# Filling of the expert slot buffer moved from the projection phase's GpSimd queue to the scan phase's sync queue, with the projection loop on GpSimd rolled up to match

A Trainium2 kernel in raw Bass, reviewed for correctness before it was run.

## The reference

~~~python
import numpy as np
import jax
import jax.numpy as jnp
def _softmax(x, axis=-1):
    return jax.nn.softmax(x, axis=axis)
def _gelu(x):
    return jax.nn.gelu(x, approximate=True)
def _silu(x):
    return jax.nn.silu(x)
def _sigmoid(x):
    return jax.nn.sigmoid(x)
def _layernorm(x, axis=-1, eps=1e-05):
    m = jnp.mean(x, axis=axis, keepdims=True)
    v = jnp.var(x, axis=axis, keepdims=True)
    return (x - m) / jnp.sqrt(v + eps)
def _scatter_add(tgt, idx, src, axis=0):
    return tgt.at[idx].add(src)
def _segment_sum(src, seg, n):
    return jax.ops.segment_sum(src, seg, n)
kernel_name = 'mk_seq_postln_d2_jaxref_r4_781a82'
def setup_inputs(seed: int=0):
    np.random.seed(seed)
    _w = jnp.asarray
    def _L0_attn_setup():
        import jax, jax.numpy as jnp
        import numpy as np
        from jax import lax
        DIM, D_STATE, D_CONV, NUM_HEADS, EXPAND = (256, 128, 4, 1, 2)
        D_INNER = EXPAND * DIM
        BATCH, SEQ = (4, 1024)
        def _silu(v):
            return v * jax.nn.sigmoid(v)
        key = jax.random.key(seed)
        ks = jax.random.split(key, 7)
        s = 0.02
        return {'x': jax.random.normal(ks[0], (BATCH, SEQ, DIM), jnp.float32), 'in_proj_w': jax.random.normal(ks[1], (2 * D_INNER, DIM), jnp.float32) * s, 'conv_w': jax.random.normal(ks[2], (D_INNER, 1, D_CONV), jnp.float32) * s, 'conv_b': jnp.zeros((D_INNER,), jnp.float32), 'x_proj_w': jax.random.normal(ks[3], (2 * D_STATE + NUM_HEADS, D_INNER), jnp.float32) * s, 'dt_proj_w': jax.random.normal(ks[4], (D_INNER, NUM_HEADS), jnp.float32) * s, 'dt_proj_b': jnp.zeros((D_INNER,), jnp.float32), 'A_log': jnp.tile(jnp.log(jnp.arange(1, D_STATE + 1, dtype=jnp.float32)), (NUM_HEADS, 1)), 'norm_w': jnp.ones((D_INNER,), jnp.float32), 'out_proj_w': jax.random.normal(ks[5], (DIM, D_INNER), jnp.float32) * s}
    _L0_attn_in = _L0_attn_setup()
    def _L0_ffn_setup():
        import jax, jax.numpy as jnp
        import numpy as np
        D_IN, D_HID = (256, 1024)
        def _ternary(key, shape):
            return jax.random.randint(key, shape, -1, 2).astype(jnp.float32)
        def _tlin(x, w, s):
            return jnp.einsum('bsi,oi->bso', x, w) * s
        key = jax.random.key(seed)
        ks = jax.random.split(key, 12)
        inv = lambda fan: 1.0 / np.sqrt(fan).astype(np.float32)
        return {'x': jax.random.normal(ks[0], (4, 512, D_IN), dtype=jnp.float32), 'w1_w': _ternary(ks[1], (D_HID, D_IN)), 'w1_s': jax.random.uniform(ks[2], (D_HID,), dtype=jnp.float32) * inv(D_IN), 'w2_w': _ternary(ks[3], (D_HID, D_IN)), 'w2_s': jax.random.uniform(ks[4], (D_HID,), dtype=jnp.float32) * inv(D_IN), 'h1_w': _ternary(ks[5], (D_HID, D_HID)), 'h1_s': jax.random.uniform(ks[6], (D_HID,), dtype=jnp.float32) * inv(D_HID), 'h2_w': _ternary(ks[7], (D_HID, D_HID)), 'h2_s': jax.random.uniform(ks[8], (D_HID,), dtype=jnp.float32) * inv(D_HID), 'w3_w': _ternary(ks[9], (D_IN, D_HID)), 'w3_s': jax.random.uniform(ks[10], (D_IN,), dtype=jnp.float32) * inv(D_HID)}
    _L0_ffn_in = _L0_ffn_setup()
    def _L1_attn_setup():
        import jax, jax.numpy as jnp
        import numpy as np
        FP32_EPS = 1.1920929e-07
        def rms_norm(x):
            return x * jax.lax.rsqrt(jnp.mean(x * x, axis=-1, keepdims=True) + FP32_EPS)
        key = jax.random.key(seed)
        k1, k2, k3, k4 = jax.random.split(key, 4)
        n_embd, n_qkv = (256, 256)
        B, T = (4, 2048)
        def casted_init(k, out_f, in_f):
            s = 3.0 ** 0.5 * in_f ** (-0.5)
            return jax.random.uniform(k, (out_f, in_f), jnp.float32, -s, s)
        return {'x': jax.random.normal(k1, (B, T, n_embd), jnp.float32), 'w_qkv': casted_init(k2, 3 * n_qkv, n_embd), 'w_swiglu': casted_init(k3, 2 * n_embd, n_qkv), 'w_out': casted_init(k4, n_embd, n_embd)}
    _L1_attn_in = _L1_attn_setup()
    def _L1_ffn_setup():
        import jax, jax.numpy as jnp
        import numpy as np
        E = 8
        K = 2
        D = 256
        key = jax.random.key(seed)
        k0, k1, k2, k3 = jax.random.split(key, 4)
        x = jax.random.normal(k0, (2, 512, D), dtype=jnp.float32)
        gate_w = jax.random.normal(k1, (D, E), dtype=jnp.float32) * 0.02
        fc_w = jax.random.normal(k2, (E, D, 4 * D), dtype=jnp.float32) * 0.02
        proj_w = jax.random.normal(k3, (E, 4 * D, D), dtype=jnp.float32) * 0.02
        return {'x': x, 'gate_w': gate_w, 'fc_w': fc_w, 'proj_w': proj_w}
    _L1_ffn_in = _L1_ffn_setup()
    _d = {'L0_attn_x': _L0_attn_in['x'], 'L0_attn_in_proj_w': _L0_attn_in['in_proj_w'], 'L0_attn_conv_w': _L0_attn_in['conv_w'], 'L0_attn_conv_b': _L0_attn_in['conv_b'], 'L0_attn_x_proj_w': _L0_attn_in['x_proj_w'], 'L0_attn_dt_proj_w': _L0_attn_in['dt_proj_w'], 'L0_attn_dt_proj_b': _L0_attn_in['dt_proj_b'], 'L0_attn_A_log': _L0_attn_in['A_log'], 'L0_attn_norm_w': _L0_attn_in['norm_w'], 'L0_attn_out_proj_w': _L0_attn_in['out_proj_w'], 'L0_ffn_w1_w': _L0_ffn_in['w1_w'], 'L0_ffn_w1_s': _L0_ffn_in['w1_s'], 'L0_ffn_w2_w': _L0_ffn_in['w2_w'], 'L0_ffn_w2_s': _L0_ffn_in['w2_s'], 'L0_ffn_h1_w': _L0_ffn_in['h1_w'], 'L0_ffn_h1_s': _L0_ffn_in['h1_s'], 'L0_ffn_h2_w': _L0_ffn_in['h2_w'], 'L0_ffn_h2_s': _L0_ffn_in['h2_s'], 'L0_ffn_w3_w': _L0_ffn_in['w3_w'], 'L0_ffn_w3_s': _L0_ffn_in['w3_s'], 'L1_attn_w_qkv': _L1_attn_in['w_qkv'], 'L1_attn_w_swiglu': _L1_attn_in['w_swiglu'], 'L1_attn_w_out': _L1_attn_in['w_out'], 'L1_ffn_gate_w': _L1_ffn_in['gate_w'], 'L1_ffn_fc_w': _L1_ffn_in['fc_w'], 'L1_ffn_proj_w': _L1_ffn_in['proj_w']}
    _x0 = _d['L0_attn_x']
    _d['L0_attn_x'] = jax.random.normal(jax.random.fold_in(jax.random.key(seed), 1), (8, 512, 256), dtype=_x0.dtype)
    del _x0
    return _d
def reference(L0_attn_x, L0_attn_in_proj_w, L0_attn_conv_w, L0_attn_conv_b, L0_attn_x_proj_w, L0_attn_dt_proj_w, L0_attn_dt_proj_b, L0_attn_A_log, L0_attn_norm_w, L0_attn_out_proj_w, L0_ffn_w1_w, L0_ffn_w1_s, L0_ffn_w2_w, L0_ffn_w2_s, L0_ffn_h1_w, L0_ffn_h1_s, L0_ffn_h2_w, L0_ffn_h2_s, L0_ffn_w3_w, L0_ffn_w3_s, L1_attn_w_qkv, L1_attn_w_swiglu, L1_attn_w_out, L1_ffn_gate_w, L1_ffn_fc_w, L1_ffn_proj_w):
    def _L0_attn_ref(x, in_proj_w, conv_w, conv_b, x_proj_w, dt_proj_w, dt_proj_b, A_log, norm_w, out_proj_w):
        import jax, jax.numpy as jnp
        import numpy as np
        from jax import lax
        DIM, D_STATE, D_CONV, NUM_HEADS, EXPAND = (256, 128, 4, 1, 2)
        D_INNER = EXPAND * DIM
        BATCH, SEQ = (4, 1024)
        def _silu(v):
            return v * jax.nn.sigmoid(v)
        batch, seq, dim = x.shape
        d_inner = conv_w.shape[0]
        d_conv = conv_w.shape[2]
        num_heads, d_state = A_log.shape
        xz = jnp.einsum('btd,ed->bte', x, in_proj_w)
        x_inner, z = jnp.split(xz, 2, axis=-1)
        x_nch = jnp.transpose(x_inner, (0, 2, 1))
        x_conv = lax.conv_general_dilated(x_nch, conv_w, window_strides=(1,), padding=[(d_conv - 1, 0)], dimension_numbers=('NCH', 'OIH', 'NCH'), feature_group_count=d_inner)
        x_conv = jnp.transpose(x_conv, (0, 2, 1)) + conv_b
        x_conv = _silu(x_conv)
        x_dbl = jnp.einsum('btd,ed->bte', x_conv, x_proj_w)
        dt = x_dbl[..., :num_heads]
        Bm = x_dbl[..., num_heads:num_heads + d_state]
        Cm = x_dbl[..., num_heads + d_state:]
        dt = jax.nn.softplus(jnp.einsum('bth,dh->btd', dt, dt_proj_w) + dt_proj_b)
        A = -jnp.exp(A_log)
        A_mean = jnp.mean(A, axis=0)
        def step(h, inp):
            u_t, dt_t, B_t, C_t = inp
            dA = jnp.exp(dt_t[:, :, None] * A_mean)
            dB = dt_t[:, :, None] * B_t[:, None, :]
            h = dA * h + dB * u_t[:, :, None]
            y_t = jnp.einsum('bds,bs->bd', h, C_t)
            return (h, y_t)
        xs = (jnp.transpose(x_conv, (1, 0, 2)), jnp.transpose(dt, (1, 0, 2)), jnp.transpose(Bm, (1, 0, 2)), jnp.transpose(Cm, (1, 0, 2)))
        h0 = jnp.zeros((batch, d_inner, d_state), x.dtype)
        _, ys = lax.scan(step, h0, xs)
        y = jnp.transpose(ys, (1, 0, 2))
        eps = jnp.finfo(y.dtype).eps
        y = y * lax.rsqrt(jnp.mean(jnp.square(y), axis=-1, keepdims=True) + eps) * norm_w
        y = y * _silu(z)
        return jnp.einsum('btd,od->bto', y, out_proj_w)
    def _L0_ffn_ref(x, w1_w, w1_s, w2_w, w2_s, h1_w, h1_s, h2_w, h2_s, w3_w, w3_s):
        import jax, jax.numpy as jnp
        import numpy as np
        D_IN, D_HID = (256, 1024)
        def _ternary(key, shape):
            return jax.random.randint(key, shape, -1, 2).astype(jnp.float32)
        def _tlin(x, w, s):
            return jnp.einsum('bsi,oi->bso', x, w) * s
        h = jax.nn.silu(_tlin(x, w1_w, w1_s)) * _tlin(x, w2_w, w2_s)
        h = jax.nn.gelu(_tlin(h, h1_w, h1_s), approximate=False)
        h = jax.nn.gelu(_tlin(h, h2_w, h2_s), approximate=False)
        return _tlin(h, w3_w, w3_s)
    def _L1_attn_ref(x, w_qkv, w_swiglu, w_out):
        import jax, jax.numpy as jnp
        import numpy as np
        FP32_EPS = 1.1920929e-07
        def rms_norm(x):
            return x * jax.lax.rsqrt(jnp.mean(x * x, axis=-1, keepdims=True) + FP32_EPS)
        qkv = jnp.einsum('btd,ed->bte', rms_norm(x), w_qkv)
        q, k, v = jnp.split(qkv, 3, axis=-1)
        q = rms_norm(q)
        k = rms_norm(k)
        w = jnp.exp(k)
        kv = w * v
        w = jnp.cumsum(w, axis=1)
        kv = jnp.cumsum(kv, axis=1)
        y = kv / (w + 1e-06)
        y = jax.nn.sigmoid(q) * y
        uv = jnp.einsum('bte,fe->btf', y, w_swiglu)
        u, g = jnp.split(uv, 2, axis=-1)
        return x + jnp.einsum('btd,ed->bte', u * jax.nn.silu(g), w_out)
    def _L1_ffn_ref(x, gate_w, fc_w, proj_w):
        import jax, jax.numpy as jnp
        import numpy as np
        E = 8
        K = 2
        D = 256
        orig_shape = x.shape
        d = orig_shape[-1]
        xt = x.reshape(-1, d)
        gates = jax.nn.softmax(xt @ gate_w, axis=-1)
        top_v, top_i = jax.lax.top_k(gates, K)
        top_v = top_v / jnp.sum(top_v, axis=-1, keepdims=True)
        h = jnp.einsum('nd,edf->enf', xt, fc_w)
        h = jax.nn.gelu(h, approximate=False)
        eo = jnp.einsum('enf,efd->end', h, proj_w)
        eo_nt = jnp.swapaxes(eo, 0, 1)
        sel = jnp.take_along_axis(eo_nt, top_i[:, :, None], axis=1)
        out = jnp.sum(sel * top_v[:, :, None], axis=1)
        return out.reshape(orig_shape)
    x = L0_attn_x
    x = _layernorm(x + _L0_attn_ref(x, L0_attn_in_proj_w, L0_attn_conv_w, L0_attn_conv_b, L0_attn_x_proj_w, L0_attn_dt_proj_w, L0_attn_dt_proj_b, L0_attn_A_log, L0_attn_norm_w, L0_attn_out_proj_w), axis=-1)
    x = _layernorm(x + _L0_ffn_ref(x, L0_ffn_w1_w, L0_ffn_w1_s, L0_ffn_w2_w, L0_ffn_w2_s, L0_ffn_h1_w, L0_ffn_h1_s, L0_ffn_h2_w, L0_ffn_h2_s, L0_ffn_w3_w, L0_ffn_w3_s), axis=-1)
    x = _layernorm(x + _L1_attn_ref(x, L1_attn_w_qkv, L1_attn_w_swiglu, L1_attn_w_out), axis=-1)
    x = _layernorm(x + _L1_ffn_ref(x, L1_ffn_gate_w, L1_ffn_fc_w, L1_ffn_proj_w), axis=-1)
    return x
_drawn_inputs = setup_inputs
def setup_inputs(seed=0):
    import zlib
    import numpy as np
    out = dict(_drawn_inputs(seed))
    spreads = {'L0_attn_conv_b': (0.0, 0.1),
     'L0_attn_dt_proj_b': (0.0, 0.8),
     'L0_attn_norm_w': (1.0, 0.6)}
    factors = {'L0_attn_conv_w': 5.396,
     'L0_attn_dt_proj_w': 8.0,
     'L0_attn_A_log': 8.0,
     'L0_ffn_w1_w': 8.0,
     'L0_ffn_w1_s': 8.0,
     'L0_ffn_w2_w': 8.0,
     'L0_ffn_w2_s': 8.0,
     'L0_ffn_h1_w': 8.0,
     'L0_ffn_h1_s': 8.0,
     'L0_ffn_h2_w': 8.0,
     'L0_ffn_h2_s': 8.0,
     'L0_ffn_w3_w': 8.0,
     'L0_ffn_w3_s': 8.0,
     'L1_attn_w_qkv': 4.914,
     'L1_attn_w_swiglu': 3.786,
     'L1_attn_w_out': 3.838}
    for name, (base, spread) in spreads.items():
        noise = np.random.default_rng([zlib.crc32(name.encode()), seed]).standard_normal(out[name].shape)
        drawn = base * np.exp(spread * noise) if base else spread * noise
        out[name] = jnp.asarray(drawn.astype(out[name].dtype))
    for name, factor in factors.items():
        out[name] = (out[name] * factor).astype(out[name].dtype)
    return out
~~~

## The kernel before

This version passed the check below.

Parts that the change does not touch are left out, as marked.

~~~python
from contextlib import ExitStack
import concourse.bass as bass
from concourse import mybir
import numpy as np
F32 = mybir.dt.float32
BF16 = mybir.dt.bfloat16
U32 = mybir.dt.uint32
ALU = mybir.AluOpType
ACT = mybir.ActivationFunctionType
AX = mybir.AxisListType.X
P = 128
BATCH, SEQ, DIM = 8, 512, 256
INNER = 512
STATE = 128
TAPS = 4
HID = 1024
EXPERTS = 8
TT = SEQ // P
KD = DIM // P
KI = INNER // P
KH = HID // P
PARTS = 3
BLK = 32
BANK = 512
NORMS = 3
TILES = BATCH * TT
JOBS = 2 * BATCH + EXPERTS
RUN = JOBS - 1
LN_EPS = 1e-5
RMS_EPS = 1.1920929e-07
FIRST = 1
def hold(eng, passed):
    eng.sem_inc(passed, 1)
def project_phase(nc, bank, d, used):
    with ExitStack() as ctx:
        def sb(name, shape, dt=F32):
            return ctx.enter_context(nc.sbuf_tensor(name, shape, dt))
        counts = []
        def dma_sem(name):
            used.append(nc.alloc_semaphore(name))
            return used[-1]
        def sem(name):
            counts.append(dma_sem(name))
            return counts[-1]
        wx = sb("p_wx", [P, KD, INNER])
        wbc = sb("p_wbc", [P, KI, 2 * STATE + 1])
        cw = sb("p_cw", [P, KI, TAPS])
        cb = sb("p_cb", [P, KI])
        dtw = sb("p_dtw", [P, INNER])
        dtb = sb("p_dtb", [P, INNER])
        ident = sb("p_ident", [P, P])
        xT = sb("p_xT", [P, KD, SEQ])
        xpad = sb("p_xpad", [P, KI, SEQ + TAPS - 1])
        conv = sb("p_conv", [P, KI, SEQ])
        xc = sb("p_xc", [P, KI, SEQ])
        bc = sb("p_bc", [P, 2, SEQ])
        r = sb("p_r", [P, TT])
        pre = sb("p_pre", [P, TT, INNER])
        mag = sb("p_mag", [P, TT, INNER])
        one = sb("p_one", [P, TT, INNER])
        lnw = sb("p_lnw", [P, TT, INNER])
        val = sb("p_val", [P, 2, TT, INNER])
        rest = sb("p_rest", [P, 2, TT, INNER])
        part = sb("p_part", [P, 2, PARTS, TT, INNER], BF16)
        wx_in = dma_sem("p_wx_in")
        w_in = dma_sem("p_w_in")
        filled = dma_sem("p_filled")
        x_in = dma_sem("p_x_in")
        pad0 = sem("p_pad0")
        xi_ps = sem("p_xi_ps")
        xi_cp = sem("p_xi_cp")
        tap = sem("p_tap")
        xc_ok = sem("p_xc_ok")
        bc_ps = sem("p_bc_ps")
        bc_cp = sem("p_bc_cp")
        bc_free = sem("p_bc_free")
        part_free = sem("p_part_free")
        bc_out = dma_sem("p_bc_out")
        r_ps = sem("p_r_ps")
        r_cp = sem("p_r_cp")
        u_ps = sem("p_u_ps")
        pre_ok = sem("p_pre_ok")
        abs_ok = sem("p_abs_ok")
        exp_ok = sem("p_exp_ok")
        one_ok = sem("p_one_ok")
        ln_ok = sem("p_ln_ok")
        err_ok = sem("p_err_ok")
        log_ok = sem("p_log_ok")
        val_ok = sem("p_val_ok")
        hi_ok = sem("p_hi_ok")
        rest_ok = sem("p_rest_ok")
        mid_ok = sem("p_mid_ok")
        lo_ok = sem("p_lo_ok")
        part_out = dma_sem("p_part_out")
        U0 = 4
        block = ctx.enter_context(nc.Block())
        @block.sync
        def _(sp):
            for q in counts:
                sp.sem_inc(q, FIRST)
            for dst, src in ((wx, "wxT"), (cw, "conv_w"), (cb, "conv_b"), (wbc, "wbcT"),
                             (dtw, "dt_w"), (dtb, "dt_b"), (ident, "ident")):
                sp.dma_start(dst[:], d[src]).then_inc(wx_in if src == "wxT" else w_in, 16)
            with sp.Fori(0, BATCH) as s:
                for c in range(2):
                    sp.wait_ge(bc_cp, FIRST + s * 2 + c + 1)
                    sp.dma_start(d["BC"][s * 2 + c], bc[:, c]).then_inc(bc_out, 16)
                sp.wait_ge(bc_out, 16 * 2 * (s + 1))
                sp.sem_inc(bc_free, 1)
                for v in range(2):
                    for c, ok in enumerate((hi_ok, mid_ok, lo_ok)):
                        sp.wait_ge(ok, FIRST + s * 2 + v + 1)
                        hold(sp, pad0)
                        sp.dma_start(d["STEP_SEQ"][v, c, s], part[:, v, c]).then_inc(part_out, 16)
                sp.wait_ge(part_out, 16 * 2 * PARTS * (s + 1))
                sp.sem_inc(part_free, 1)
        @block.gpsimd
        def _(pool):
            pool.dma_start(xT[:], d["xT"][0]).then_inc(x_in, 16)
            def cut(s):
                for v in range(2):
                    pool.wait_ge(mid_ok, FIRST + (s - 1) * 2 + v + 1)
                    pool.wait_ge(hi_ok, FIRST + s * 2 + v + 1)
                    pool.tensor_tensor(rest[:, v], val[:, v], part[:, v, 0], ALU.subtract).then_inc(rest_ok, 1)
                for v in range(2):
                    pool.wait_ge(mid_ok, FIRST + s * 2 + v + 1)
                    pool.wait_ge(rest_ok, FIRST + s * 2 + v + 1)
                    pool.tensor_tensor(part[:, v, 2], rest[:, v], part[:, v, 1], ALU.subtract).then_inc(lo_ok, 1)
            def load(s):
                pool.wait_ge(xi_ps, FIRST + s * KI)
                pool.dma_start(xT[:], d["xT"][s]).then_inc(x_in, 16)
            load(1)
            load(2)
            cut(0)
            for i in range(JOBS * SEQ // (BATCH * SEQ)):
                pool.dma_start(d["SLOTS_FILL"][i], d["x_rows"]).then_inc(filled, 16)
            with pool.Fori(2, BATCH - 1) as s:
                load(s + 1)
                cut(s - 1)
            cut(BATCH - 2)
            cut(BATCH - 1)
            pool.wait_ge(filled, 16 * (JOBS * SEQ // (BATCH * SEQ)))
        @block.tensor
        def _(pe):
            pe.wait_ge(wx_in, 16)
            def inner(s):
                pe.wait_ge(x_in, 16 * (s + 1))
                pe.wait_ge(xi_cp, FIRST + s * KI)
                for e in range(KI):
                    for k in range(KD):
                        mm = pe.matmul(bank[:, e], wx[:, k, e * P:(e + 1) * P], xT[:, k],
                                       start=(k == 0), stop=(k == KD - 1))
                    mm.then_inc(xi_ps, 1)
            def products(s):
                pe.wait_ge(val_ok, FIRST + s * 2)
                pe.wait_ge(xc_ok, FIRST + (s + 1) * KI)
                for i in range(TT):
                    for k in range(KI):
                        mm = pe.matmul(bank[:, U0 + 2, i:i + 1], xc[:, k, i * P:(i + 1) * P], wbc[:, k, 0:1],
                                       start=(k == 0), stop=(k == KI - 1))
                mm.then_inc(r_ps, 1)
                for c in range(2):
                    for k in range(KI):
                        mm = pe.matmul(bank[:, U0 + c], wbc[:, k, 1 + c * STATE:1 + (c + 1) * STATE],
                                       xc[:, k], start=(k == 0), stop=(k == KI - 1))
                    mm.then_inc(bc_ps, 1)
                for i in (3, 2, 0, 1):
                    if i < 2:
                        pe.wait_ge(bc_cp, FIRST + s * 2 + i + 1)
                    if i == 2:
                        pe.wait_ge(r_cp, FIRST + s + 1)
                    for k in range(KI):
                        mm = pe.transpose(bank[:, U0 + i, k * P:(k + 1) * P], xc[:, k, i * P:(i + 1) * P],
                                          ident[:])
                mm.then_inc(u_ps, 1)
            inner(0)
            pe.wait_ge(w_in, 16 * 6)
            with pe.Fori(0, BATCH - 1) as s:
                inner(s + 1)
                products(s)
            products(BATCH - 1)
        @block.scalar
        def _(act):
            def inner(s):
                act.wait_ge(pad0, FIRST + 1)
                act.wait_ge(tap, FIRST + s * KI * TAPS)
                for e in range(KI):
                    act.wait_ge(xi_ps, FIRST + s * KI + e + 1)
                    act.activation(xpad[:, e, TAPS - 1:], bank[:, e], ACT.Copy).then_inc(xi_cp, 1)
            def silu(s):
                act.wait_ge(u_ps, FIRST + s)
                for e in range(KI):
                    act.wait_ge(tap, FIRST + (s * KI + e + 1) * TAPS)
                    act.activation(xc[:, e], conv[:, e], ACT.Silu).then_inc(xc_ok, 1)
            def b_and_c(s):
                act.wait_ge(bc_free, FIRST + s)
                for c in range(2):
                    act.wait_ge(bc_ps, FIRST + s * 2 + c + 1)
                    act.activation(bc[:, c], bank[:, U0 + c], ACT.Copy).then_inc(bc_cp, 1)
            def softplus(s):
                act.wait_ge(pre_ok, FIRST + (s + 1) * TT)
                act.wait_ge(log_ok, FIRST + s)
                act.activation(mag[:], pre[:], ACT.Abs).then_inc(abs_ok, 1)
                act.wait_ge(abs_ok, FIRST + s + 1)
                act.activation(mag[:], mag[:], ACT.Exp, scale=-1.0).then_inc(exp_ok, 1)
                act.wait_ge(one_ok, FIRST + s + 1)
                act.activation(lnw[:], one[:], ACT.Ln).then_inc(ln_ok, 1)
            def first_parts(s):
                act.wait_ge(part_free, FIRST + s)
                for v in range(2):
                    act.wait_ge(val_ok, FIRST + s * 2 + v + 1)
                    act.activation(part[:, v, 0], val[:, v], ACT.Copy).then_inc(hi_ok, 1)
# ... lines 213 to 218 left out
            b_and_c(0)
            with act.Fori(1, BATCH) as s:
                inner(s)
                softplus(s - 1)
# ... lines 223 to 230 left out
        def _(dve):
# ... lines 232 to 272 left out
                dve.wait_ge(u_ps, FIRST + s + 1)
                dve.tensor_tensor(val[:, 1], val[:, 0], bank[:, U0:], ALU.mult).then_inc(val_ok, 1)
            for e in range(KI):
                taps(0, e)
            column(0)
            argument(0)
            with dve.Fori(1, BATCH) as s:
                taps(s, 0)
                taps(s, 1)
                one_more(s - 1)
                taps(s, 2)
                taps(s, 3)
                lost(s - 1)
                steps(s - 1)
                column(s)
                argument(s)
            one_more(BATCH - 1)
            lost(BATCH - 1)
            steps(BATCH - 1)
LANES = 4
TEAMS = BATCH // LANES
GROUP = 4
CHUNKS = BLK // GROUP
UNITS = LANES * BLK
READS = LANES * CHUNKS
HALVES = 2
TURNS = SEQ // (HALVES * BLK)
POOL_COLS = 352
DT_BANKS, V_BANKS, Y_BANKS = 2, 4, LANES // 2
A_SLOTS = 8
H_SLOTS = 2 * LANES * GROUP
CREDIT = HALVES * UNITS
AHEAD = 2
STORES = Y_BANKS * GROUP
COPY_AT = (12, 19)
STORE_AT = tuple(range(24, 24 + 12 * STORES, 12))
def scan_phase(nc, bank, d, used):
    with ExitStack() as ctx:
        def sb(name, shape, dt=F32):
            return ctx.enter_context(nc.sbuf_tensor(name, shape, dt))
        def sem(name):
            used.append(nc.alloc_semaphore(name))
            return used[-1]
        pick = sb("s_pick", [P, BLK, P], BF16)
        a_log = sb("s_a_log", [P, 1])
        a_neg = sb("s_a_neg", [P, 2])
        step = sb("s_step", [P, HALVES, LANES, 2, INNER], BF16)
        bcol = sb("s_bcol", [P, HALVES, LANES, BLK])
        ccol = sb("s_ccol", [P, HALVES, LANES, BLK])
        cdiag = sb("s_cdiag", [P, HALVES, LANES, GROUP, CHUNKS, 32])
        decay = sb("s_decay", [P, A_SLOTS, INNER])
        kept = sb("s_kept", [P, LANES, INNER])
        h = sb("s_h", [P, H_SLOTS, INNER])
        y = sb("s_y", [P, Y_BANKS, INNER])
        w_in = sem("s_w_in")
        rest_zeroed = sem("s_rest_zeroed")
        h_zeroed = sem("s_h_zeroed")
        a_ok = sem("s_a_ok")
        in_blk = [sem(f"s_in_blk{k}") for k in range(HALVES)]
        diag_ok = sem("s_diag_ok")
        dt_ps = sem("s_dt_ps")
        v_ps = sem("s_v_ps")
        decay_ok = sem("s_decay_ok")
        pool_kept = sem("s_pool_kept")
        dve_kept = sem("s_dve_kept")
        h_ok = sem("s_h_ok")
        h_zero = sem("s_h_zero")
        read_ok = sem("s_read_ok")
        y_cp = sem("s_y_cp")
        y_out = sem("s_y_out")
        passed = sem("s_passed")
        sp_passed = sem("s_sp_passed")
        block = ctx.enter_context(nc.Block())
        DT0, V0, Y0 = 0, DT_BANKS, DT_BANKS + V_BANKS
        IN_ONE = LANES * (2 * PARTS + 2) * 16
        def turns(team, it):
            return team * TURNS + it
        @block.sync
        def _(sp):
            sp.dma_start(pick[:], d["pick"]).then_inc(w_in, 16)
            sp.dma_start(a_log[:], d["A_log"]).then_inc(w_in, 16)
            with sp.Fori(0, TEAMS) as team:
                with sp.Fori(0, TURNS) as it:
                    n = turns(team, it)
                    for k in range(HALVES):
                        sp.wait_ge(h_ok, n * (HALVES * UNITS) + CREDIT + (k + 1 - HALVES) * UNITS)
                        hold(sp, sp_passed)
                        sp.wait_ge(diag_ok, n * (HALVES * LANES) + CREDIT + (k + 1 - HALVES) * LANES)
                        hold(sp, sp_passed)
                        for b in range(LANES):
                            s = team * LANES + b
                            for v in range(2):
                                for c in range(PARTS):
                                    sp.dma_start(step[c * BLK:(c + 1) * BLK, k, b, v],
                                                 d["STEP_BLK"][v, c, s * (SEQ // BLK) + it * HALVES + k]
                                                 ).then_inc(in_blk[k], 16)
                            for c, dst in ((0, bcol), (1, ccol)):
                                sp.dma_start(dst[:, k, b],
                                             d["BC"][s * 2 + c, :, bass.ds((it * HALVES + k) * BLK, BLK)]
                                             ).then_inc(in_blk[k], 16)
        @block.tensor
        def _(pe):
            pe.sem_inc(read_ok, CREDIT - LANES)
            pe.wait_ge(w_in, 32)
            pe.wait_ge(rest_zeroed, 2)
            pe.wait_ge(h_zeroed, 1)
            for j in range(Y_BANKS):
                for q in range(GROUP):
                    pe.matmul(bank[q * 32:(q + 1) * 32, Y0 + j], cdiag[:, 0, 0, q, 0], h[:, H_SLOTS - 1],
                              start=True, stop=False)
            def read_out(n, g, b):
                k, c = g // CHUNKS % HALVES, g % CHUNKS
                pe.wait_ge(h_ok, n * (HALVES * UNITS) + CREDIT + (g + 1) * GROUP * LANES - LANES + b + 1)
                if c == 0:
                    pe.wait_ge(diag_ok, (n * HALVES + k) * LANES + CREDIT + b + 1)
                if c == 0 and b % 2 == 0:
                    pe.wait_ge(y_cp, (n * HALVES + k) * Y_BANKS + CREDIT + b // 2 + 1)
                for q in range(GROUP):
                    slot = ((g * GROUP + q) * LANES + b) % H_SLOTS
                    mm = pe.matmul(bank[q * 32:(q + 1) * 32, Y0 + b // 2], cdiag[:, k, b, q, c],
                                   h[:, slot], start=(c == 0 and b % 2 == 0),
                                   stop=(c == CHUNKS - 1 and b % 2 == 1))
                mm.then_inc(read_ok, 1)
            with pe.Fori(0, TEAMS) as team:
                with pe.Fori(0, TURNS) as it:
                    n = turns(team, it)
                    u0 = n * (HALVES * UNITS)
                    def broadcast_dt(u):
                        k, t, b = u // UNITS, u % UNITS // LANES, u % LANES
                        if u % UNITS == 0:
                            pe.wait_ge(in_blk[k], (n + 1) * IN_ONE)
                        pe.wait_ge(decay_ok, u0 + CREDIT + u + 1 - DT_BANKS)
                        pe.matmul(bank[:, DT0 + u % DT_BANKS], pick[:, t], step[:, k, b, 0],
                                  start=True, stop=True).then_inc(dt_ps, 1)
                    for u in range(AHEAD):
                        broadcast_dt(u)
                    for u in range(HALVES * UNITS):
                        k, t, b = u // UNITS, u % UNITS // LANES, u % LANES
                        if u + AHEAD < HALVES * UNITS:
                            broadcast_dt(u + AHEAD)
                        pe.wait_ge(h_ok, u0 + CREDIT + u + 1 - V_BANKS)
                        pe.matmul(bank[:, V0 + u % V_BANKS], pick[:, t], step[:, k, b, 1],
                                  start=True, stop=True).then_inc(v_ps, 1)
                        if b == LANES - 1:
                            g = k * CHUNKS + t // GROUP
                            if g:
                                read_out(n, g - 1, t % GROUP)
                            elif t == 0:
                                for q in range(LANES):
                                    read_out(n, -1, q)
            for b in range(LANES):
                read_out(TEAMS * TURNS, -1, b)
        @block.scalar
        def _(act):
            act.sem_inc(decay_ok, CREDIT)
            act.sem_inc(y_cp, CREDIT)
            act.dma_start(a_neg[:, 0:1], d["A_log"]).then_inc(y_out, 16)
            act.wait_ge(y_out, 16)
            act.wait_ge(w_in, 32)
            act.activation(a_neg[:, 0:1], a_log[:], ACT.Exp).then_inc(a_ok, 1)
            act.wait_ge(a_ok, 1)
            act.activation(a_neg[:, 1:2], a_neg[:, 0:1], ACT.Copy, scale=-1.0).then_inc(a_ok, 1)
            act.wait_ge(a_ok, 2)
            def y_copy(m, j):
                act.wait_ge(read_ok, m * READS + CREDIT - (LANES - 2 * j - 2))
                act.wait_ge(y_out, m * (STORES * 16) + 16)
                act.activation(y[:, j], bank[:, Y0 + j], ACT.Copy).then_inc(y_cp, 1)
            def y_store(m, i):
                j, q = i // GROUP, i % GROUP
                act.wait_ge(y_cp, m * Y_BANKS + CREDIT + j + 1)
                act.dma_start(d["Y_BLK"][m, j, q], y[q * 32:q * 32 + 2 * CHUNKS, j]).then_inc(y_out, 16)
            with act.Fori(0, TEAMS) as team:
                with act.Fori(0, TURNS) as it:
                    n = turns(team, it)
                    u0 = n * (HALVES * UNITS)
                    for u in range(HALVES * UNITS):
# ... lines 449 to 456 left out
                        if late in STORE_AT:
                            y_store(n * HALVES + k, STORE_AT.index(late))
            last = TEAMS * TURNS * HALVES
            for j in range(Y_BANKS):
                y_copy(last, j)
# ... lines 462 to 470 left out
        def _(pool):
# ... lines 472 to 475 left out
            pool.sem_inc(diag_ok, CREDIT)
            with pool.Fori(0, TEAMS) as team:
                with pool.Fori(0, TURNS) as it:
                    n = turns(team, it)
                    u0 = n * (HALVES * UNITS)
# ... lines 481 to 498 left out
        def _(dve):
            dve.memset(h[:, H_SLOTS - LANES * GROUP:], 0.0).then_inc(h_zeroed, 1)
            dve.sem_inc(dve_kept, CREDIT)
            dve.sem_inc(h_ok, CREDIT)
            with dve.Fori(0, TEAMS) as team:
                dve.wait_ge(read_ok, team * (TURNS * HALVES * READS) + CREDIT)
                for b in range(LANES):
                    dve.memset(h[:, H_SLOTS - LANES + b], 0.0).then_inc(h_zero, 1)
                with dve.Fori(0, TURNS) as it:
                    n = turns(team, it)
                    u0 = n * (HALVES * UNITS)
# ... lines 510 to 529 left out
def mix_phase(nc, bank, d):
    with ExitStack() as ctx:
        def sb(name, shape, dt=F32):
            return ctx.enter_context(nc.sbuf_tensor(name, shape, dt))
        def sem(name):
            return ctx.enter_context(nc.semaphore(name))
# ... lines 536 to 562 left out
        DMA_SEMS = "y_in x_in xT_in out_dma".split()
        COUNTS = """const_ok z_ps z_ok sq rs_ln rs_ok g1 g_ok gT_ps gT_ok o_ps xt_ps xt_a xt_v res_ok
# ... lines 565 to 567 left out
        PER_NORM = "pre st_ok mv_ok ln_l ln_ok lnx".split()
# ... lines 569 to 571 left out
        WEIGHTS = {"gate": ("wz", "norm_w", "ident", "wo"), "mlp_in": ("w1", "w2", "s1", "s2"),
# ... lines 573 to 579 left out
        def _(sp):
            for name, q in sems.items():
                if name not in DMA_SEMS:
                    sp.sem_inc(q, FIRST)
            def load(s):
                sp.wait_ge(S("o_ps"), FIRST + s * TT)
                if s >= 2:
# ... lines 587 to 590 left out
                sp.wait_ge(S("lnx", 0), FIRST + s * TT)
                sp.dma_start(xa[:], d["x_tiles"][s]).then_inc(S("x_in"), 16)
            def store(s):
                sp.wait_ge(S("lnx", 2), FIRST + (s + 1) * TT)
# ... lines 595 to 597 left out
            for k in WEIGHTS["gate"]:
                sp.dma_start(w[k][:], d[k]).then_inc(w_in["gate"], 16)
            load(0)
            load(1)
            for s in range(BATCH):
                if s + 2 < BATCH:
                    load(s + 2)
                store(s)
        @block.gpsimd
        def _(pool):
# ... lines 608 to 613 left out
            def keep(s):
# ... lines 615 to 617 left out
                pool.tensor_copy(res[:], xn1[:]).then_inc(S("res_ok"), 1)
            with pool.Fori(0, BATCH - 1) as s:
                pool.wait_ge(S("z_ps"), FIRST + (s + 1) * TT)
                pool.dma_start(xT[:], d["xT"][s + 1]).then_inc(S("xT_in"), 16)
# ... lines 622 to 624 left out
        def _(pe):
# ... lines 626 to 769 left out
            body(0, False, True)
            with pe.Fori(1, BATCH - 1) as s:
                body(s, True, True)
            body(BATCH - 1, True, False)
# ... lines 774 to 776 left out
        def _(act):
# ... lines 778 to 891 left out
            body(0, False, True)
            with act.Fori(1, BATCH - 1) as s:
                body(s, True, True)
            body(BATCH - 1, True, False)
# ... lines 896 to 900 left out
        def _(dve):
# ... lines 902 to 1042 left out
            body(0, False, True)
            with dve.Fori(1, BATCH - 1) as s:
                body(s, True, True)
            body(BATCH - 1, True, False)
# ... lines 1047 to 1051 left out
LEAD = 4
def expert_phase(nc, bank, d, out):
    with ExitStack() as ctx:
        def sb(name, shape, dt=F32):
            return ctx.enter_context(nc.sbuf_tensor(name, shape, dt))
        def sem(name):
            return ctx.enter_context(nc.semaphore(name))
        names = {"gate": [P, KD, EXPERTS], "ident": [P, P], "lane": [P, TILES * EXPERTS], "before": [P, P],
                 "ones": [P, P], "fresh": [P, EXPERTS * TILES], "job": [P, JOBS], "pcol": [P, 1]}
        w = {k: sb("e_" + k, shape) for k, shape in names.items()}
        x = sb("e_x", [P, TILES, DIM])
# ... lines 1063 to 1081 left out
        slot = sb("e_slot", [P, 2, TILES], U32)
        whose = sb("e_whose", [P, JOBS])
        rows = sb("e_rows", [P, JOBS], U32)
        st = sb("e_st", [P, TILES, 6])
        mv = sb("e_mv", [P, TILES, 2])
# ... lines 1087 to 1108 left out
        NW = len(names)
# ... lines 1110 to 1112 left out
        def _(sp):
# ... lines 1114 to 1122 left out
            def store(j, slot_):
# ... lines 1124 to 1127 left out
                sp.dma_start(d["EXPERT_OUT_TILES"][j], made[:, slot_]).then_inc(made_out, 16)
            with sp.Fori(0, (RUN - 1) // 2) as it:
                for r in range(2):
                    j = it * 2 + r
# ... lines 1132 to 1173 left out
        def _(pe):
# ... lines 1175 to 1236 left out
            turn(1, 1, 0)
            with pe.Fori(0, (RUN - 1) // 2) as it:
                j = it * 2 + 1
                up(j, 1, it)
# ... lines 1241 to 1247 left out
        def _(act):
# ... lines 1249 to 1268 left out
            turned(1)
            with act.Fori(0, (RUN - 1) // 2) as it:
                for r in range(2):
                    gelu(it * 2 + 1 + r, (r + 1) % 2)
# ... lines 1273 to 1281 left out
        def _(dve):
# ... lines 1283 to 1350 left out
            for k in range(2):
                dve.tensor_tensor(placed[:, k], pick[:, k], place[:], ALU.mult).then_inc(placed_ok, 1)
            dve.wait_ge(placed_ok, 2)
            dve.tensor_reduce(slotf[:], placed[:], AX, ALU.add).then_inc(slotf_ok, 1)
            dve.wait_ge(slotf_ok, 1)
            dve.tensor_copy(slot[:], slotf[:]).then_inc(slot_ok, 1)
            first, second = top[:, 1, :, 0], top[:, 1, :, 1]
            dve.tensor_tensor(share[:, 0], first, second, ALU.add).then_inc(share_ok, 1)
            dve.wait_ge(share_ok, 1)
            dve.reciprocal(share[:, 1], share[:, 0]).then_inc(share_ok, 1)
            dve.wait_ge(share_ok, 2)
            dve.tensor_tensor(share[:, 2], first, share[:, 1], ALU.mult).then_inc(share_ok, 1)
            dve.tensor_tensor(share[:, 3], second, share[:, 1], ALU.mult).then_inc(share_ok, 1)
            def turned(j):
                dve.wait_ge(T_ps, LEAD + j + 1)
                dve.tensor_copy(cT[:, 0, 1], bank[:, T0 + 1]).then_inc(T_v, 1)
            def result(j, r):
                dve.wait_ge(made_free, LEAD + j)
                for half in range(2):
                    dve.wait_ge(down_ps, LEAD + 2 * j + half + 1)
                    dve.tensor_copy(made[:, r, 2 * half:2 * half + 2].rearrange("p i d -> p (i d)"),
                                    bank[:, D0 + half]).then_inc(made_ok, 1)
            dve.wait_ge(made_out, 16)
            turned(0)
            turned(1)
            with dve.Fori(0, (RUN - 1) // 2) as it:
                for r in range(2):
                    turned(it * 2 + 2 + r)
                    result(it * 2 + r, r)
            result(RUN - 1, (RUN - 1) % 2)
            dve.wait_ge(share_ok, 4)
            for s in range(BATCH):
                mine = range(s * TT, (s + 1) * TT)
                dve.wait_ge(got_in[s], 16 * 2 * TT)
                for c in mine:
                    dve.scalar_tensor_tensor(out=x[:, c], in0=got[:, 0, c], scalar=share[:, 2, c:c + 1],
                                             in1=x[:, c], op0=ALU.mult, op1=ALU.add).then_inc(sum1, 1)
                for c in mine:
                    dve.wait_ge(sum1, c + 1)
                    dve.scalar_tensor_tensor(out=x[:, c], in0=got[:, 1, c], scalar=share[:, 3, c:c + 1],
                                             in1=x[:, c], op0=ALU.mult, op1=ALU.add).then_inc(sum2, 1)
                for c in mine:
                    dve.wait_ge(sum2, c + 1)
                    dve.bn_stats(st[:, c], x[:, c]).then_inc(st_ok, 1)
                for c in mine:
                    dve.wait_ge(st_ok, c + 1)
                    dve.bn_aggr(mv[:, c], st[:, c]).then_inc(mv_ok, 1)
                dve.wait_ge(mv_ok, (s + 1) * TT)
                dve.wait_ge(ln_ok, s + 1)
                for c in mine:
                    dve.tensor_scalar(got[:, 0, c], x[:, c], mv[:, c, 0:1], rstd[:, c:c + 1],
                                      ALU.subtract, ALU.mult).then_inc(y_ok, 1)
def block_kernel(nc, d, out):
    with ExitStack() as ctx:
        bank = ctx.enter_context(nc.psum_tensor("bank", [P, 8, BANK], F32))
        step = nc.dram_tensor("step_parts", (2 * PARTS * BATCH * SEQ, INNER), BF16, kind="Internal").ap()
        bcm = nc.dram_tensor("b_and_c", (BATCH * 2 * STATE, SEQ), F32, kind="Internal").ap()
        y = nc.dram_tensor("y_scan", (LANES * BLK + BATCH * SEQ, INNER), F32, kind="Internal").ap()
        d = dict(d)
        d["STEP_BLK"] = step.rearrange("(v c n p) d -> v c n p d", v=2, c=PARTS, p=BLK)
        d["STEP_SEQ"] = step.rearrange("(v c s i p) d -> v c s p i d", v=2, c=PARTS, i=TT, p=P)
        d["BC"] = bcm.rearrange("(n p) t -> n p t", p=P)
        d["Y_BLK"] = y.rearrange("(m j r q) d -> m j q r d", j=Y_BANKS, r=2 * CHUNKS, q=GROUP)
        d["Y_SEQ"] = y[LANES * BLK:].rearrange("(g i k b r) d -> g b k r i d", g=TEAMS, k=P // BLK,
                                               b=LANES, r=BLK)
        mixed = nc.dram_tensor("mixed", (BATCH, P, TT, DIM), F32, kind="Internal").ap()
        slots = nc.dram_tensor("slots", (JOBS * SEQ, DIM), F32, kind="Internal").ap()
        outs = nc.dram_tensor("expert_out", (RUN * SEQ, DIM), F32, kind="Internal").ap()
        d["MIXED"] = mixed
        d["SLOTS"], d["EXPERT_OUT"] = slots, outs
        d["SLOTS_FILL"] = slots.rearrange("(n r) d -> n r d", r=BATCH * SEQ)
        d["x_rows"] = d["x_tiles"].rearrange("s p i d -> (s p i) d")
        d["SLOT_TILES"] = slots.rearrange("(j i p) d -> j p i d", i=TT, p=P)
        d["EXPERT_OUT_TILES"] = outs.rearrange("(j i p) d -> j p i d", i=TT, p=P)
        d["FC_ROWS"] = d["fc"].rearrange("e p k h -> (e p) (k h)")
        d["PJ_ROWS"] = d["pj"].rearrange("e p k h -> (e p) (k h)")
        for phase in (project_phase, scan_phase):
            used = []
            phase(nc, bank, d, used)
            nc.clear_and_free_semaphores(used)
            nc.all_engine_barrier()
        mix_phase(nc, bank, d)
        expert_phase(nc, bank, d, out)
def kernel(**inputs):
    import concourse.bacc as _bacc
    from concourse.bass_utils import run_bass_kernel_spmd as _run
    g = {k: np.asarray(v) for k, v in inputs.items()}
    def tall(a):
        return a.reshape(a.shape[0] // P, P, -1).transpose(1, 0, 2)
    def row(a):
        return np.broadcast_to(a.reshape(1, -1), (P, a.size))
    def col(a):
        return a.reshape(-1, P).T
    x = g["L0_attn_x"]
    w_in = g["L0_attn_in_proj_w"]
    xp = g["L0_attn_x_proj_w"]
    pick = np.zeros((P, BLK, P), np.float32)
    for c in range(PARTS):
        for t in range(BLK):
            pick[c * BLK + t, t] = 1.0
    arrays = {
        "xT": x.transpose(0, 2, 1).reshape(BATCH, KD, P, SEQ).transpose(0, 2, 1, 3),
        "x_tiles": x.reshape(BATCH, TT, P, DIM).transpose(0, 2, 1, 3),
        "wxT": tall(w_in[:INNER].T), "wz": tall(w_in[INNER:].T), "wbcT": tall(xp.T),
        "conv_w": tall(g["L0_attn_conv_w"][:, 0]), "conv_b": col(g["L0_attn_conv_b"]),
        "dt_w": row(g["L0_attn_dt_proj_w"]), "dt_b": row(g["L0_attn_dt_proj_b"]),
        "A_log": g["L0_attn_A_log"].T, "norm_w": row(g["L0_attn_norm_w"]),
        "wo": tall(g["L0_attn_out_proj_w"].T),
        "w1": tall(g["L0_ffn_w1_w"].T), "w2": tall(g["L0_ffn_w2_w"].T),
        "h1": tall(g["L0_ffn_h1_w"].T), "h2": tall(g["L0_ffn_h2_w"].T), "w3": tall(g["L0_ffn_w3_w"].T),
        "s1": col(g["L0_ffn_w1_s"]), "s2": col(g["L0_ffn_w2_s"]), "sh1": col(g["L0_ffn_h1_s"]),
        "sh2": col(g["L0_ffn_h2_s"]), "s3": row(g["L0_ffn_w3_s"]),
        "qkv": tall(g["L1_attn_w_qkv"].T), "swi": tall(g["L1_attn_w_swiglu"].T),
        "wout": tall(g["L1_attn_w_out"].T), "gate": tall(g["L1_ffn_gate_w"]),
        "fc": np.stack([tall(a) for a in g["L1_ffn_fc_w"]]), "pj": np.stack([tall(a) for a in g["L1_ffn_proj_w"]]),
        "ident": np.eye(P, dtype=np.float32),
        "lane": row(np.tile(np.arange(EXPERTS, dtype=np.float32), TILES)),
        "before": np.triu(np.ones((P, P), np.float32), 1), "ones": np.ones((P, P), np.float32),
        "fresh": row(np.tile((np.arange(TILES) > 0).astype(np.float32), EXPERTS)),
        "job": row(np.arange(JOBS, dtype=np.float32)), "pcol": np.arange(P, dtype=np.float32).reshape(P, 1),
        "pick": pick.astype(mybir.dt.np(BF16)),
    }
    nc = _bacc.Bacc("TRN2", target_bir_lowering=False, num_devices=1)
    d, feed = {}, {}
    for k, a in arrays.items():
        a = np.ascontiguousarray(a)
        feed[f"in_{k}"] = a
        d[k] = nc.dram_tensor(f"in_{k}", a.shape, mybir.dt.from_np(a.dtype), kind="ExternalInput").ap()
    out = nc.dram_tensor("out", (BATCH, P, TT, DIM), F32, kind="ExternalOutput").ap()
    block_kernel(nc, d, out)
    r = _run(nc, [feed], core_ids=[0]).results[0]["out"]
    return np.ascontiguousarray(np.asarray(r).transpose(0, 2, 1, 3)).reshape(BATCH, SEQ, DIM)
~~~

## The change

The expert phase needs every row of the DRAM tensor `slots` to hold finite data before it scatters tokens there. This version takes that fill out of the projection phase, where three large copies sat on the GpSimd queue, and spreads it over the scan as sixteen smaller DRAM-to-DRAM copies, one per turn, issued from the sync engine. With the fill gone, the peeled `load(2)` and `cut(0)` go back into the GpSimd loop. The scan waits for all sixteen copies before it ends, so later phases find the slots filled.

~~~diff
--- before.py
+++ after.py
@@ -63,9 +63,8 @@
         rest = sb("p_rest", [P, 2, TT, INNER])
         part = sb("p_part", [P, 2, PARTS, TT, INNER], BF16)
         wx_in = dma_sem("p_wx_in")
         w_in = dma_sem("p_w_in")
-        filled = dma_sem("p_filled")
         x_in = dma_sem("p_x_in")
         pad0 = sem("p_pad0")
         xi_ps = sem("p_xi_ps")
         xi_cp = sem("p_xi_cp")
@@ -129,18 +128,13 @@
             def load(s):
                 pool.wait_ge(xi_ps, FIRST + s * KI)
                 pool.dma_start(xT[:], d["xT"][s]).then_inc(x_in, 16)
             load(1)
-            load(2)
-            cut(0)
-            for i in range(JOBS * SEQ // (BATCH * SEQ)):
-                pool.dma_start(d["SLOTS_FILL"][i], d["x_rows"]).then_inc(filled, 16)
-            with pool.Fori(2, BATCH - 1) as s:
+            with pool.Fori(1, BATCH - 1) as s:
                 load(s + 1)
                 cut(s - 1)
             cut(BATCH - 2)
             cut(BATCH - 1)
-            pool.wait_ge(filled, 16 * (JOBS * SEQ // (BATCH * SEQ)))
         @block.tensor
         def _(pe):
             pe.wait_ge(wx_in, 16)
             def inner(s):
@@ -339,8 +333,9 @@
         h_zero = sem("s_h_zero")
         read_ok = sem("s_read_ok")
         y_cp = sem("s_y_cp")
         y_out = sem("s_y_out")
+        filled = sem("s_filled")
         passed = sem("s_passed")
         sp_passed = sem("s_sp_passed")
         block = ctx.enter_context(nc.Block())
         DT0, V0, Y0 = 0, DT_BANKS, DT_BANKS + V_BANKS
@@ -369,8 +364,10 @@
                             for c, dst in ((0, bcol), (1, ccol)):
                                 sp.dma_start(dst[:, k, b],
                                              d["BC"][s * 2 + c, :, bass.ds((it * HALVES + k) * BLK, BLK)]
                                              ).then_inc(in_blk[k], 16)
+                    sp.dma_start(d["SLOTS_FILL"][n], d["x_rows"]).then_inc(filled, 16)
+            sp.wait_ge(filled, 16 * TEAMS * TURNS)
         @block.tensor
         def _(pe):
             pe.sem_inc(read_ok, CREDIT - LANES)
             pe.wait_ge(w_in, 32)
@@ -1417,10 +1414,10 @@
         slots = nc.dram_tensor("slots", (JOBS * SEQ, DIM), F32, kind="Internal").ap()
         outs = nc.dram_tensor("expert_out", (RUN * SEQ, DIM), F32, kind="Internal").ap()
         d["MIXED"] = mixed
         d["SLOTS"], d["EXPERT_OUT"] = slots, outs
-        d["SLOTS_FILL"] = slots.rearrange("(n r) d -> n r d", r=BATCH * SEQ)
-        d["x_rows"] = d["x_tiles"].rearrange("s p i d -> (s p i) d")
+        d["SLOTS_FILL"] = slots.rearrange("(n r) d -> n r d", n=TEAMS * TURNS)
+        d["x_rows"] = d["x_tiles"].rearrange("s p i d -> (s p i) d")[0:JOBS * SEQ // (TEAMS * TURNS)]
         d["SLOT_TILES"] = slots.rearrange("(j i p) d -> j p i d", i=TT, p=P)
         d["EXPERT_OUT_TILES"] = outs.rearrange("(j i p) d -> j p i d", i=TT, p=P)
         d["FC_ROWS"] = d["fc"].rearrange("e p k h -> (e p) (k h)")
         d["PJ_ROWS"] = d["pj"].rearrange("e p k h -> (e p) (k h)")
~~~

## The check

The check is the build for the chip, then a run in the instruction-level simulator with its race detector on. The run must end, and the outputs must be finite and agree with the reference within bounds. The ways it can end:

A. it passes
B. a data race: two accesses to the same memory (SBUF, PSUM or DRAM) that nothing orders, a PSUM bank conflict among them
C. a semaphore race: a wait that different increments can meet, or an increment or clear that is not ordered with a wait and can change what the wait sees
D. deadlock or hang: instructions wait on each other for ever, whether the build finds the cycle, the simulator stops, or the run times out
E. NaN or inf turns up in an output or on the way
F. wrong values: finite, but they differ from the reference by more than the check allows
G. a read of memory that was never written or still holds another tile's data, or an access out of bounds
H. the build refuses the kernel: no space, an operand or instruction that the hardware rules do not allow, or a check of the builder such as low-precision accumulation
I. the chip stops the program with an error

## The review, before the run

**Coverage of the fill.** `TEAMS * TURNS` is 2 * 8 = 16 and `JOBS * SEQ` is 24 * 512 = 12288 rows. `SLOTS_FILL` therefore becomes [16, 768, 256]. `x_rows` is cut to `[0:JOBS * SEQ // (TEAMS * TURNS)]`, which is 768 of 4096 rows, so source and destination shapes agree.

`n = turns(team, it)` runs over 0..15, each value once. Every row is written once and no index leaves the tensor. The source is the input itself, so the padding rows stay finite.

**Ordering of the fill against the expert phase.** All sixteen copies increment `filled` by 16. The only wait is `sp.wait_ge(filled, 16 * TEAMS * TURNS)`, which is 256, the whole total. No partial count is waited on, so copies in flight together cannot satisfy it early.

The wait stands after both loops and before the block ends. `nc.clear_and_free_semaphores(used)` and `nc.all_engine_barrier()` follow. `filled` comes from `sem`, so it is in `used` and is cleared with the rest. The visible mix-phase code does not touch `slots`, and the expert phase comes after the barrier.

**Effect on the scan's own loads.** The new DMA follows both halves' loads and uses its own semaphore. `in_blk[k]` still receives `IN_ONE` = 4 * 8 * 16 = 512 per turn, so `pe.wait_ge(in_blk[k], (n + 1) * IN_ONE)` is unchanged. The fill waits on nothing, so it can delay later loads on the queue but cannot close a cycle. It touches no SBUF or PSUM.

**Legality of the DMA.** A runtime index into a DRAM view already occurs in `d["STEP_BLK"][v, c, s * (SEQ // BLK) + it * HALVES + k]` on the same engine. The row count 768 divides by 16. Even at one per 1 KiB row, each engine gets at most about 48 data descriptors per copy. The Trainium skill's "DMA: Bandwidth & Descriptors" page puts the sync-queue limit at 65,535 per engine, and it reports DRAM-to-DRAM copies on that queue. No cast or accumulate is asked for.

**GpSimd order in the projection.** Before: loads 0, 1, 2, `cut(0)`, then for s = 2..6 `load(s + 1)` and `cut(s - 1)`, then cuts 6 and 7. After: loads 0 and 1, then for s = 1..6 the same pair, then cuts 6 and 7. Both unroll to load 0, 1, 2, cut 0, load 3, cut 1, up to load 7, cut 5, cut 6, cut 7.

Every wait has the same value at the same place. The reuse of `xT`, `rest` and `part` is ordered as it was. Dropping the trailing `filled` wait frees no other buffer, since that semaphore guarded only the fill.

**Place that deserves the least trust.** `cut(0)` now runs with a loop register. The first wait is `FIRST + (s - 1) * 2 + v + 1` with inner s = loop - 1. At loop = 1 the subterm (s - 1) is -1, and the result is 1 - 2 + v + 1 = v.

The waits are thus for 0 and 1, as they were with Python constants. The 0 passes at once. The 1 is met by `sp.sem_inc(q, FIRST)`, which already served the accepted version. The risk is only that a negative intermediate or a runtime wait of 0 is treated differently from a constant. Ordinary signed or wrapping 32-bit arithmetic gives the right value, and the final value is never negative.

**Other points.** One semaphore leaves the projection and one joins the scan, which then has 20. `filled` peaks at 256, well below the 8192 that `in_blk` reaches. Numerics of the real rows are untouched. Padding rows now repeat the first 768 input rows and are only filler. The remaining doubt is a use of the shortened `x_rows` in code not shown, but its one visible use is the fill.

Chances: A 0.86, B 0.03, C 0.03, D 0.03, E 0.01, F 0.01, G 0.01, H 0.02, I 0.00.

Forecast: A

## The result

The version passed the check.

## Which parts matter

Each of these was run through the same check:

- the change without its part at lines 67 to 67 (from `filled = dma_sem("p_filled")`) of the kernel before: passed the check
- the change without its part at lines 373 to 373 (from `@block.tensor`) of the kernel before: produced NaN or inf ("NonfiniteError: slots has 59392 nan elements, 45.3125%")

## Why

The change rests on three things: the fill reaches every row of `slots`, it lands before the expert phase begins, and the GpSimd stream of the projection keeps its order. The version passed with the race detector on.

**Coverage.** `TEAMS * TURNS` is 2 * 8 = 16, and `JOBS * SEQ` is 24 * 512 = 12288 rows. The view with `n=TEAMS*TURNS` therefore has pieces of 768 rows, and `d["x_rows"]` is cut to the same 768. The index `n = turns(team, it)` takes each value from 0 to 15 once. Keeping `r=BATCH * SEQ` in the view would have left only 3 pieces for 16 indices, and leaving `x_rows` whole would have set 4096 source rows against 768 (both not run).

**The fill itself carries weight.** The run without the part inserted before `@block.tensor` in the scan lost both the copies and their wait. It stopped with "NonfiniteError: slots has 59392 nan elements, 45.3125%". The percentage puts the total at 131072 elements, which is 512 * 256, the size of one `SLOT_TILES[j]`. The NaN count equals 232 rows of 256 elements each. This fits a job tile with 280 rows written by other means and 232 rows that only the fill supplies. The tool message does not name the job or the reading instruction.

**Ordering.** In code order the sync engine issues a fill as the last step of each turn, then after both loops runs `sp.wait_ge(filled, 16 * TEAMS * TURNS)`. The target is 256, and the sixteen copies add 16 each, so only completion of all of them can meet it. The semaphore clear and `nc.all_engine_barrier()` come after the scan. A smaller target, or no wait at all, would have let late increments meet the clear (not run). The ablation removed copies and wait together, so it says nothing about the wait alone.

**The scan's own counts.** The fill has its own semaphore. Had it counted on `in_blk[k]`, `pe.wait_ge(in_blk[k], (n + 1) * IN_ONE)` could have passed before the step data landed (not run). With `filled`, each half still receives 32 DMAs times 16 = 512 per turn from the loads alone.

**The projection's GpSimd stream.** The old code ran `load(1)`, `load(2)`, `cut(0)`, then the loop from 2 to 6. The new loop runs from 1 to 6, and its first trip is `load(2)`, `cut(0)`. The unrolled order is the same apart from the missing fills. In that first trip the term `(s - 1) * 2` inside `cut` is -2, and the first wait on `mid_ok` for each `v` comes to 0 and 1, as before. The pass shows that the build and the simulator handle this with a loop register.

**The removed declaration.** The version that kept `filled = dma_sem("p_filled")` also passed. An unused semaphore in the projection does no harm, so that deletion is tidying.

The evidence does not settle whether the shorter fill source or the move to the sync queue changed the run time.

## On a chip

The Trainium skill's DMA page says that DMAs from all issuing engines share the same 16 DMA engines and interleave, so the sixteen fills may delay the scan's loads on a chip by an amount that nothing shown measures. What unwritten rows of `slots` would hold on a chip is also not shown; the NaN count comes from the simulator.

## The review in hindsight

The forecast of a pass was right. The deciding step was the match of total against wait: "The only wait is `sp.wait_ge(filled, 16 * TEAMS * TURNS)`, which is 256, the whole total." Together with the row count of 16 * 768 = 12288 and the barrier after the scan, it closed both the race and the unwritten-row suspicions from the code.

The unrolling of the GpSimd loop was also sound. It took the doubtful wait in `cut(0)` down to its number, found 0 and 1 as in the earlier version, and kept the remaining doubt about the negative intermediate small. The pass bears that out.

The review said that the padding rows stay finite, and the paragraph under The change says that every row must hold finite data. The run without the fill confirms that need: with the copies gone, 45.3125% of the elements named in the message were NaN. The review's phrase "only filler" is fair for their values, but the run shows that their being written is required.

## What to carry to other kernels

When an initialising copy moves to another phase or queue, check three things: the rows covered by all trips together, the increments against the final wait, and the place of that wait before the barrier that its readers rely on. Here, leaving the copies out made the check fail with NaN, so padding rows that look unimportant still had to be written. Give the moved copies a semaphore of their own: the Trainium skill's DMA page warns that two DMAs in flight on one semaphore can fill each other's count. The sixteen fills here do share `filled`, and the code waits on their whole total and on no partial count.
